# Experts phase: up-projection produced already transposed, with the routing weight applied when the down-projection is read out

A Trainium2 kernel in raw Bass, reviewed for correctness before it was run.

## The reference

~~~python
import numpy as np
import jax
import jax.numpy as jnp
def _softmax(x, axis=-1):
    return jax.nn.softmax(x, axis=axis)
def _gelu(x):
    return jax.nn.gelu(x, approximate=True)
def _silu(x):
    return jax.nn.silu(x)
def _sigmoid(x):
    return jax.nn.sigmoid(x)
def _layernorm(x, axis=-1, eps=1e-05):
    m = jnp.mean(x, axis=axis, keepdims=True)
    v = jnp.var(x, axis=axis, keepdims=True)
    return (x - m) / jnp.sqrt(v + eps)
def _scatter_add(tgt, idx, src, axis=0):
    return tgt.at[idx].add(src)
def _segment_sum(src, seg, n):
    return jax.ops.segment_sum(src, seg, n)
kernel_name = 'mk_lm_tower_d1_tok_ids1024_r4_c0cdb6'
def setup_inputs(seed: int=0):
    np.random.seed(seed)
    _w = jnp.asarray
    def _rec_inputs():
        import jax
        import jax.numpy as jnp
        _rk = jax.random.key(seed)
        x = jax.random.randint(jax.random.fold_in(_rk, 1), (4, 1024), 0, 12564, jnp.int32)
        return x
    x = _rec_inputs()
    def _L0_tok_setup():
        import jax, jax.numpy as jnp
        import numpy as np
        VOCAB = 50257
        D_MODEL = 256
        N_BASES = 4
        B, S = (8, 2048)
        key = jax.random.key(seed)
        k1, k2, k3, k4 = jax.random.split(key, 4)
        x = jax.random.randint(k1, (B, S), 0, VOCAB, dtype=jnp.int32).astype(jnp.int64)
        coeff_weight = jax.random.normal(k2, (VOCAB, N_BASES), dtype=jnp.float32)
        base_embed_weight = jax.random.normal(k3, (N_BASES, D_MODEL), dtype=jnp.float32)
        lang_bias = jax.random.normal(k4, (N_BASES, D_MODEL), dtype=jnp.float32)
        return {'x': x, 'lang_id': 2, 'coeff_weight': coeff_weight, 'base_embed_weight': base_embed_weight, 'lang_bias': lang_bias}
    _L0_tok_all = _L0_tok_setup()
    _L0_tok_in = {k: v for k, v in _L0_tok_all.items() if k in ('coeff_weight', 'base_embed_weight', 'lang_bias')}
    del _L0_tok_all
    def _L0_attn_setup():
        import jax, jax.numpy as jnp
        import numpy as np
        import math
        B, S, D, H = (4, 512, 256, 16)
        DK = D // H
        key = jax.random.key(seed)
        ks = jax.random.split(key, 5)
        scale = 1.0 / math.sqrt(D)
        return {'x': jax.random.normal(ks[0], (B, S, D), dtype=jnp.float32), 'Wv': jax.random.normal(ks[1], (D, D), dtype=jnp.float32) * scale, 'bv': jax.random.normal(ks[2], (D,), dtype=jnp.float32) * scale, 'Wo': jax.random.normal(ks[3], (D, D), dtype=jnp.float32) * scale, 'bo': jax.random.normal(ks[4], (D,), dtype=jnp.float32) * scale}
    _L0_attn_all = _L0_attn_setup()
    _L0_attn_in = {k: v for k, v in _L0_attn_all.items() if k in ('Wv', 'bv', 'Wo', 'bo')}
    del _L0_attn_all
    def _L0_ffn_setup():
        import jax, jax.numpy as jnp
        import numpy as np
        NUM_EXPERTS = 8
        TOP_K = 2
        MOE_DIM = 512
        def _moe_forward(x, moe_router, moe_w13, moe_w2):
            b, s, d = x.shape
            x_flat = x.reshape(b * s, d)
            router_logits = jnp.einsum('td,de->te', x_flat, moe_router)
            topk_logits, topk_idx = jax.lax.top_k(router_logits, TOP_K)
            topk_weights = jax.nn.softmax(topk_logits, axis=-1).astype(x.dtype)
            tokens = x_flat.shape[0]
            expert_ids = topk_idx.reshape(tokens * TOP_K)
            dispatch_weights = topk_weights.reshape(tokens * TOP_K)
            sort_idx = jnp.argsort(expert_ids, axis=0)
            token_ids = jnp.arange(tokens * TOP_K, dtype=jnp.int32) // TOP_K
            token_ids_sort = token_ids[sort_idx]
            x_sort = x_flat[token_ids_sort]
            w_sort = dispatch_weights[sort_idx].astype(x_flat.dtype)
            group_sizes = jnp.bincount(expert_ids, length=NUM_EXPERTS).astype(jnp.int32)
            w13_out = jax.lax.ragged_dot(x_sort, moe_w13, group_sizes)
            gate, up = jnp.split(w13_out, [MOE_DIM], axis=-1)
            hidden = jax.nn.silu(gate) * up
            out_dispatch = jax.lax.ragged_dot(hidden, moe_w2, group_sizes)
            out_flat = jnp.zeros_like(x_flat).at[token_ids_sort].add(out_dispatch * w_sort[:, None], mode='drop')
            return out_flat.reshape(b, s, d)
        key = jax.random.key(seed)
        k1, k2, k3, k4 = jax.random.split(key, 4)
        B, S, D = (4, 512, 256)
        x = jax.random.normal(k1, (B, S, D), dtype=jnp.float32)
        moe_router = jax.random.normal(k2, (D, NUM_EXPERTS), dtype=jnp.float32) * 0.02
        moe_w13 = jax.random.normal(k3, (NUM_EXPERTS, D, 2 * MOE_DIM), dtype=jnp.float32) * 0.02
        moe_w2 = jax.random.normal(k4, (NUM_EXPERTS, MOE_DIM, D), dtype=jnp.float32) * 0.02
        return {'x': x, 'moe_router': moe_router, 'moe_w13': moe_w13, 'moe_w2': moe_w2}
    _L0_ffn_all = _L0_ffn_setup()
    _L0_ffn_in = {k: v for k, v in _L0_ffn_all.items() if k in ('moe_router', 'moe_w13', 'moe_w2')}
    del _L0_ffn_all
    return {'x': x, 'L0_tok_coeff_weight': _L0_tok_in['coeff_weight'], 'L0_tok_base_embed_weight': _L0_tok_in['base_embed_weight'], 'L0_tok_lang_bias': _L0_tok_in['lang_bias'], 'L0_attn_Wv': _L0_attn_in['Wv'], 'L0_attn_bv': _L0_attn_in['bv'], 'L0_attn_Wo': _L0_attn_in['Wo'], 'L0_attn_bo': _L0_attn_in['bo'], 'L0_ffn_moe_router': _L0_ffn_in['moe_router'], 'L0_ffn_moe_w13': _L0_ffn_in['moe_w13'], 'L0_ffn_moe_w2': _L0_ffn_in['moe_w2']}
def reference(x, L0_tok_coeff_weight, L0_tok_base_embed_weight, L0_tok_lang_bias, L0_attn_Wv, L0_attn_bv, L0_attn_Wo, L0_attn_bo, L0_ffn_moe_router, L0_ffn_moe_w13, L0_ffn_moe_w2):
    import jax
    import jax.numpy as jnp
    def _L0_tok_ref(x, lang_id, coeff_weight, base_embed_weight, lang_bias):
        import jax, jax.numpy as jnp
        import numpy as np
        VOCAB = 50257
        D_MODEL = 256
        N_BASES = 4
        B, S = (8, 2048)
        coeff = jax.nn.softmax(coeff_weight[x], axis=-1)
        bases = base_embed_weight + lang_bias
        scale = jnp.sqrt(jnp.asarray(bases.shape[1], dtype=bases.dtype))
        out = jnp.einsum('bsn,nd->bsd', coeff, bases) * scale
        out = out + lang_bias[lang_id] * 0.1
        return out
    def _L0_attn_ref(x, Wv, bv, Wo, bo):
        import jax, jax.numpy as jnp
        import numpy as np
        import math
        B, S, D, H = (4, 512, 256, 16)
        DK = D // H
        b, s, d = x.shape
        h, dk = (H, DK)
        p = jnp.einsum('bsd,ed->bse', x, Wv) + bv
        p = p.reshape(b, s, h, dk).transpose(0, 2, 1, 3)
        q = k = v = p
        scores = jnp.einsum('bhqd,bhkd->bhqk', q, k) / math.sqrt(dk)
        attn = jax.nn.softmax(scores, axis=-1)
        out = jnp.einsum('bhqk,bhkd->bhqd', attn, v)
        out = out.reshape(b, s, h * dk)
        return jnp.einsum('bsd,ed->bse', out, Wo) + bo
    def _L0_ffn_ref(x, moe_router, moe_w13, moe_w2):
        import jax, jax.numpy as jnp
        import numpy as np
        NUM_EXPERTS = 8
        TOP_K = 2
        MOE_DIM = 512
        def _moe_forward(x, moe_router, moe_w13, moe_w2):
            b, s, d = x.shape
            x_flat = x.reshape(b * s, d)
            router_logits = jnp.einsum('td,de->te', x_flat, moe_router)
            topk_logits, topk_idx = jax.lax.top_k(router_logits, TOP_K)
            topk_weights = jax.nn.softmax(topk_logits, axis=-1).astype(x.dtype)
            tokens = x_flat.shape[0]
            expert_ids = topk_idx.reshape(tokens * TOP_K)
            dispatch_weights = topk_weights.reshape(tokens * TOP_K)
            sort_idx = jnp.argsort(expert_ids, axis=0)
            token_ids = jnp.arange(tokens * TOP_K, dtype=jnp.int32) // TOP_K
            token_ids_sort = token_ids[sort_idx]
            x_sort = x_flat[token_ids_sort]
            w_sort = dispatch_weights[sort_idx].astype(x_flat.dtype)
            group_sizes = jnp.bincount(expert_ids, length=NUM_EXPERTS).astype(jnp.int32)
            w13_out = jax.lax.ragged_dot(x_sort, moe_w13, group_sizes)
            gate, up = jnp.split(w13_out, [MOE_DIM], axis=-1)
            hidden = jax.nn.silu(gate) * up
            out_dispatch = jax.lax.ragged_dot(hidden, moe_w2, group_sizes)
            out_flat = jnp.zeros_like(x_flat).at[token_ids_sort].add(out_dispatch * w_sort[:, None], mode='drop')
            return out_flat.reshape(b, s, d)
        return _moe_forward(x, moe_router, moe_w13, moe_w2)
    h = _L0_tok_ref(x, 2, L0_tok_coeff_weight, L0_tok_base_embed_weight, L0_tok_lang_bias)
    h = h + _L0_attn_ref(_layernorm(h, axis=-1), L0_attn_Wv, L0_attn_bv, L0_attn_Wo, L0_attn_bo)
    h = h + _L0_ffn_ref(_layernorm(h, axis=-1), L0_ffn_moe_router, L0_ffn_moe_w13, L0_ffn_moe_w2)
    return h
_drawn_inputs = setup_inputs
def setup_inputs(seed=0):
    import zlib
    import numpy as np
    out = dict(_drawn_inputs(seed))
    spreads = {}
    factors = {'L0_attn_bv': 8.0,
     'L0_attn_bo': 8.0,
     'L0_ffn_moe_router': 8.0,
     'L0_ffn_moe_w13': 8.0,
     'L0_ffn_moe_w2': 8.0}
    for name, (base, spread) in spreads.items():
        noise = np.random.default_rng([zlib.crc32(name.encode()), seed]).standard_normal(out[name].shape)
        drawn = base * np.exp(spread * noise) if base else spread * noise
        out[name] = jnp.asarray(drawn.astype(out[name].dtype))
    for name, factor in factors.items():
        out[name] = (out[name] * factor).astype(out[name].dtype)
    return out
~~~

## The kernel before

This version passed the check below.

Parts that the change does not touch are left out, as marked.

~~~python
from contextlib import ExitStack
import concourse.bass as bass
from concourse import mybir
F32 = mybir.dt.float32
BF16 = mybir.dt.bfloat16
F16 = mybir.dt.float16
I32 = mybir.dt.int32
U32 = mybir.dt.uint32
ALU = mybir.AluOpType
ACT = mybir.ActivationFunctionType
X = mybir.AxisListType.X
ds = bass.ds
P = 128
NBATCH, S, D = 4, 1024, 256
T = NBATCH * S
NT = T // P
KT = S // P
H = 16
DK = D // H
NB = 4
NA = NB + 1
E, FF = 8, 512
PART = 32
NSPLIT = 6
HG = H // 4
XR0 = 64
XC0 = XR0 + NA
XROWS = XC0 + NB
NJ = D // DK
NR = S // NJ
ETILES = 2 * T // P + E
ECOLS = ETILES + 2
USUAL = ETILES - 4
SAFE = 40.0
XW = D + 2
DE = D + E
SLOTS = T // P
TROWS = 3 * P
FREE = 2
XBUF = 4
WIDE, BUFS, RING = 3, 2, 5
GROUPS = NBATCH * HG
GITEMS = 4 * 2 * KT
GQUADS = GITEMS // 4
ITEMS = GROUPS * GITEMS
UNITS = -(-ITEMS // WIDE)
EPS = 1e-5
# ... lines 48 to 61 left out
def weights_phase(nc, g, ins, sem, tmp):
    PS = g.PS
# ... lines 64 to 208 left out
def tokens_phase(nc, g, sem, tmp):
    PS = g.PS
# ... lines 211 to 222 left out
    UT = NT // 8
# ... lines 224 to 226 left out
    SUBMAX, VAR, XTOK, AKREP, DMAX, GMAX = range(1, 7)
    with nc.Block() as block:
        @block.vector
        def _(dve):
# ... lines 231 to 288 left out
            link(dve.tensor_copy(shift_p[:, 1:2], shift_r[:, 0:1]))
            link(dve.tensor_tensor(shift_r[:, 1:2], shift_r[:, 0:1], shift_p[:, 1:2], ALU.subtract))
            link(dve.tensor_copy(shift_p[:, 2:3], shift_r[:, 1:2]))
            for k in range(3):
# ... lines 293 to 299 left out
        def _(act):
            act.wait_ge(dve_out, SUBMAX)
            act.activation(g.cw[:], g.cw[:], ACT.Exp).then_inc(act_step, 1)
            act.activation(gall[0:1, 0:1], g.ident[0:1, 0:1], ACT.Sqrt)
            act.wait_ge(dve_out, VAR)
            act.activation(rstd[:], var[:], ACT.Sqrt).then_inc(act_step, 1)
            for n in range(1, 8, 2):
                act.wait_ge(xT_mm, n + 1)
                act.copy(g.xT[XR0:XROWS, 512 * n:512 * n + 512], PS[XR0:XROWS, n, :]).then_inc(xT_copied[1], 1)
            for n in range(1, 4, 2):
                act.wait_ge(ak_mm, n + 1)
                act.copy(g.ak[:, S * n:S * n + S], PS[:, n, :].bitcast(BF16)).then_inc(ak_copied[1], 1)
            act.wait_ge(xq_ready, 1)
            for n in range(4):
                act.wait_ge(ak_mm, n + 1)
                if n % 2 == 0:
                    act.wait_ge(ak_copied[0], n // 2 + 1)
                act.copy(g.xq[0:32, S * n:S * n + S].rearrange("p (j r) -> p j r", j=NJ),
                         PS[0:32, n, :].bitcast(BF16).rearrange("p (r j) -> p j r", j=NJ)).then_inc(xq_copied, 1)
        @block.gpsimd
# ... lines 320 to 345 left out
        def _(pe):
            def own_scores(n):
                if n >= 4:
                    pe.wait_ge(u_times_a, n - 3)
                else:
                    pe.wait_ge(xT_copied[n % 2], n // 2 + 3)
                for i in range(UT):
# ... lines 353 to 357 left out
            for t in range(NT):
                last = pe.transpose(PS[0:XROWS, t // 4, P * (t % 4):P * (t % 4) + P], g.xtok[:, t, :], g.ident[:])
                if t % 4 == 3:
                    last.then_inc(xT_mm, 1)
# ... lines 362 to 373 left out
            pe.wait_ge(xq_copied, 2)
            pe.transpose(PS[0:H, 0, 0:P], dmax[:], g.ident[:]).then_inc(pe_step, 1)
            pe.wait_ge(dve_out, GMAX)
            pe.transpose(PS[0:1, 1, 0:H], gmax[:, 0:1], g.ident[0:H, 0:H]).then_inc(pe_step, 1)
def row_maxima_phase(nc, g, sem, tmp):
    PS = g.PS
    xTr, xtile = tmp("xTr", [P, T]), tmp("xtile", [XROWS, 2, P])
    part, rest = tmp("rm_part", [H, 2, 512], BF16), tmp("rm_rest", [H, 2, 512])
    u_s, rmax = tmp("u_s", [P, HG, 4, P]), tmp("rmax", [P, NT, H])
    zeroed, replicated, u_mm, u_copied = sem("rm_zeroed"), sem("rm_replicated"), sem("rm_u_mm"), sem("rm_u_copied")
    tile_in, scored, maxed, negated = sem("rm_tile_in"), sem("rm_scored"), sem("rm_maxed"), sem("rm_negated")
    turned, taken = sem("rm_turned"), sem("rm_taken")
    with nc.Block() as block:
        @block.sync
        def _(sp):
            needed = sp.value_load(g.flag[0:1, 0:1], min_val=0, max_val=1)
            with sp.If(needed > 0):
                sp.wait_ge(zeroed, 2)
                for k in range(4):
                    sp.dma_start(xTr[32 * k:32 * k + NA, :], g.xT[XR0:XC0, 0:T]).then_inc(replicated, 16)
                sp.wait_ge(replicated, 64)
        @block.vector
        def _(dve):
            needed = dve.value_load(g.flag[0:1, 0:1], min_val=0, max_val=1)
            with dve.If(needed > 0):
                dve.sem_inc(u_copied, FREE)
                dve.sem_inc(maxed, FREE)
                dve.memset(xTr[:], 0.0).then_inc(zeroed, 1)
                dve.memset(u_s[:], 0.0).then_inc(zeroed, 1)
                dve.wait_ge(zeroed, 2)
                with dve.Fori(0, NBATCH) as b:
                    with dve.Fori(0, KT) as q:
                        t = b * KT + q
                        dve.wait_ge(u_mm, t + FREE)
                        dve.tensor_copy(xtile[XR0:XC0, 0, :], g.xT[XR0:XC0, ds(t * P, P)]).then_inc(tile_in, 1)
                        dve.wait_ge(u_mm, t + 1 + FREE)
                        dve.wait_ge(scored, t * H + FREE)
                        for k in range(4):
                            r = slice(32 * k, 32 * k + 32)
                            last = dve.tensor_copy(u_s[r, :, k, :], PS[r, 0, :].rearrange("p (h q) -> p h q", h=HG))
                        last.then_inc(u_copied, 1)
                        for h in range(H):
                            dve.wait_ge(scored, t * H + h + 1 + FREE)
                            m = 2 + 2 * (h % 2)
                            dve.tensor_reduce(rmax[:, ds(t, 1), h], PS[:, m:m + 2, :].rearrange("p b k -> p (b k)").unsqueeze(1), X, ALU.max).then_inc(maxed, 1)
                dve.wait_ge(maxed, NT * H + FREE)
                dve.tensor_scalar(g.xtok[:, :, 0:H], rmax[:], -1.0, None, ALU.mult).then_inc(negated, 1)
# ... lines 421 to 423 left out
                for n in range(8):
# ... lines 425 to 427 left out
                    link(dve.tensor_copy(part[:, 0], shift))
                    link(dve.tensor_tensor(rest[:, 0], shift, part[:, 0], ALU.subtract))
                    link(dve.tensor_copy(part[:, 1], rest[:, 0]))
                    link(dve.tensor_tensor(rest[:, 1], rest[:, 0], part[:, 1], ALU.subtract))
                    dve.tensor_copy(spread[32:32 + H], part[:, 0].rearrange("p (r j) -> p r j", j=NJ))
                    dve.tensor_copy(spread[64:64 + H], part[:, 1].rearrange("p (r j) -> p r j", j=NJ))
                    link(dve.tensor_copy(spread[96:96 + H], rest[:, 1].rearrange("p (r j) -> p r j", j=NJ)))
        @block.tensor
        def _(pe):
            needed = pe.value_load(g.flag[0:1, 0:1], min_val=0, max_val=1)
            with pe.If(needed > 0):
                pe.sem_inc(u_mm, FREE)
                pe.sem_inc(scored, FREE)
                pe.wait_ge(replicated, 64)
                with pe.Fori(0, NBATCH) as b:
                    with pe.Fori(0, KT) as q:
# ... lines 444 to 451 left out
                        for h in range(H):
                            m = 2 + 2 * (h % 2)
                            pe.wait_ge(maxed, t * H + max(h - 1, 0) + FREE)
                            for c in range(2):
                                last = pe.matmul(PS[:, m + c, :], u_s[:, h // 4, h % 4, :],
                                                 xTr[:, ds(b * S + c * 512, 512)], start=True, stop=True)
                            last.then_inc(scored, 1)
                pe.wait_ge(negated, 1)
                for n in range(8):
                    for i in range(4):
                        last = pe.transpose(PS[0:H, n, P * i:P * i + P], g.xtok[:, 4 * n + i, 0:H], g.ident[:])
                    last.then_inc(turned, 1)
def attention_phase(nc, g, ins, out, sem, tmp):
# ... lines 465 to 477 left out
    run = tmp("run", [P, 2, 2, E])
    place, prod = tmp("place", [P, 2, E]), tmp("prod", [P, 2, 2 * E])
    pos, pos_i = tmp("pos", [P, 4]), tmp("pos_i", [P, 2, 4], I32)
    stats, var, seed = tmp("stats", [P, 2, 6]), tmp("var_h", [P, 2]), tmp("seed", [P, 2], I32)
    mean, spread, y, t1 = tmp("mean", [P, 2]), tmp("spread", [P, 2]), tmp("y", [P, 2]), tmp("t1_h", [P, 2])
    rstd, gap, even = tmp("rstd_h", [P, 2]), tmp("gap", [P, 2, 2, 2]), tmp("even", [P, 2])
    WB = 3
    w_raw = tmp("w_raw", [P, WB, 2 * FF])
    count_i, tiles = tmp("count_i", [P, E], I32), tmp("tiles", [P, E])
    first = [tmp(f"first{i}", [P, E]) for i in range(4)]
# ... lines 488 to 509 left out
    ACC, UB = 6, 7
    ZT, TRI, TOT = 256, 288, 288 + 2 * E
    pieces = []
    for e in range(E):
        for c in range(2):
            pieces.append((w13[e, P * c:P * c + P, :], g.w13_p[:, 0, c, e, :], g.w13_p[:, 1, c, e, :]))
    for e in range(E):
        pieces.append((w2[e].rearrange("(c p) d -> p c d", p=P), g.w2_p[:, 0, :, e, :], g.w2_p[:, 1, :, e, :]))
    W13 = 2 * E
    def raw(n):
        piece = w_raw[:, n % WB, :]
        return piece if n < W13 else piece.rearrange("p (c d) -> p c d", c=4)
    def unit_items(u):
        return range(WIDE * u, min(WIDE * u + WIDE, ITEMS))
# ... lines 524 to 527 left out
    with nc.Block() as block:
        @block.sync
        def _(sp):
# ... lines 531 to 561 left out
            store_x(GROUPS - 1)
            for n in range(W13 + WB + 3, len(pieces)):
                load(n)
            for k in range(2):
# ... lines 566 to 568 left out
        def _(pe):
            def query_product(grp, half):
                n, b, hg = 2 * grp + half, grp // HG, grp % HG
                if n >= 1:
                    pe.wait_ge(u_read, n)
                if half == 0 and grp == 1:
                    pe.wait_ge(pair_copied, 2)
                if half == 0 and grp >= 2:
                    pe.wait_ge(h_copied, 2 * (grp - 2) + 2)
                pe.matmul(PS[:, UB, :], g.krb[:, P * hg:P * hg + P],
                          g.xq[:, S * b + 512 * half:S * b + 512 * half + 512], start=True, stop=True).then_inc(u_mm, 1)
            def scores(u):
                if u >= BUFS:
                    pe.wait_ge(exp_done, u - BUFS + 1)
                for i, item in enumerate(unit_items(u)):
                    grp, kt, c, slot = place_of(item)
                    if item % GITEMS == 0:
                        pe.wait_ge(qf_ready, 2 * grp + 2)
                    r, k0 = slice(32 * slot, 32 * slot + 32), S * (grp // HG) + P * kt
                    last = pe.matmul(PS[:, WIDE * (u % BUFS) + i, :], g.ak[r, k0:k0 + P],
                                     qf[r, grp % 2, 512 * c:512 * c + 512], start=True, stop=True)
# ... lines 590 to 609 left out
            def turn(grp):
                pe.wait_ge(fold_read, grp + 1)
                for kk in range(2):
                    last = pe.transpose(PS[0:NR, UB, ZT + P * kk:ZT + P * kk + P],
                                        z[:, grp % 2, 2 * kk:2 * kk + 2].rearrange("p h j n -> p (h j n)"), g.ident[:])
                last.then_inc(z_turned, 1)
            def tile_rows(grp, kk):
# ... lines 617 to 622 left out
                if kk == 0:
                    pe.wait_ge(z_placed, grp + 1)
                else:
                    pe.wait_ge(h_copied, 2 * grp + 1)
                pe.matmul(PS[:, UB, 0:DE], g.xT[:, P * t:P * t + P], g.resid[:], start=True, stop=False)
# ... lines 628 to 670 left out
            def after(quad):
# ... lines 672 to 683 left out
                if grp >= 1:
# ... lines 685 to 688 left out
                    if at in (5, 7):
                        tile_rows(grp - 1, int(at == 7))
                if at in (8, 10) and grp + 1 < GROUPS:
                    query_product(grp + 1, int(at == 10))
                if at == 13 and grp >= 1:
                    rank(grp - 1)
# ... lines 695 to 717 left out
            pe.wait_ge(table_copied, 1)
            pe.transpose(PS[:, 0, 0:P], table_f[:], g.ident[:]).then_inc(table_turned, 1)
        @block.gpsimd
        def _(pool):
            def low(n):
                pool.wait_ge(w_hi, n + 1)
                pool.tensor_tensor(pieces[n][2], raw(n), pieces[n][1], ALU.subtract).then_inc(w_lo, 1)
            def note(grp):
                pool.wait_ge(pos_ready, grp + 1)
# ... lines 727 to 746 left out
            pool.indirect_dma_start(table_s[:], None, g.table,
                                    bass.IndirectOffsetOnAxis(row[:].bitcast(U32), 0),
                                    bounds_check=TROWS - 1, oob_is_err=True).then_inc(table_in, 16)
            for n in range(W13 + WB, len(pieces)):
                low(n)
        @block.scalar
        def _(act):
# ... lines 754 to 757 left out
            def high(n):
                act.wait_ge(w_in[n % WB], 16 * (n // WB + 1))
                act.copy(pieces[n][1], raw(n)).then_inc(w_hi, 1)
            for u in range(UNITS):
                act.wait_ge(scores_ready, u + 1)
                if u >= RING:
                    act.wait_ge(summed, (WIDE * (u - RING) + WIDE - 1) // 4 + 1)
                n, buf, at = len(unit_items(u)), WIDE * (u % BUFS), WIDE * (u % RING)
                act.activation(prob[:, at:at + n, :].rearrange("p n q -> p (n q)"),
                               PS[:, buf:buf + n, :].rearrange("p c q -> p (c q)"), ACT.Exp).then_inc(exp_done, 1)
# ... lines 768 to 774 left out
            gap_exp(GROUPS - 1)
            for n in range(W13 + WB + 3, len(pieces)):
                high(n)
        @block.vector
        def _(dve):
            link = Chain(dve, dve_step)
            def query_features(grp, half):
                n = 2 * grp + half
                dve.wait_ge(u_mm, n + 1)
                dve.tensor_copy(u1[:], PS[:, UB, :]).then_inc(u_step, 1)
# ... lines 785 to 788 left out
                dve.wait_ge(u_step, 2 * n + 2)
                if half == 0 and grp >= 2:
                    dve.wait_ge(scores_ready, (GITEMS * (grp - 1) - 1) // WIDE + 1)
                dve.scalar_tensor_tensor(qf[:, grp % 2, 512 * half:512 * half + 512], u2[:], g.part_c[:, 1:2], ures[:],
                                         ALU.mult, ALU.add).then_inc(qf_ready, 1)
                dve.wait_ge(qf_ready, n + 1)
# ... lines 795 to 831 left out
            def normalise(grp):
# ... lines 833 to 837 left out
                dve.tensor_tensor(var[:], stats[:, :, 2], stats[:, :, 5], ALU.add)
                link(dve.tensor_tensor(spread[:], stats[:, :, 1], stats[:, :, 4], ALU.subtract))
                link(dve.tensor_tensor(spread[:], spread[:], spread[:], ALU.mult))
                link(dve.tensor_scalar(spread[:], spread[:], 0.25, EPS, ALU.mult, ALU.add))
                link(dve.scalar_tensor_tensor(var[:], var[:], 1.0 / D, spread[:], ALU.mult, ALU.add))
                link(dve.tensor_scalar(seed[:], var[:].bitcast(I32), 1, None, ALU.logical_shift_right))
                link(dve.tensor_scalar(y[:].bitcast(I32), seed[:], -1.0, 1597463007.0, ALU.mult, ALU.add))
                for scale in (1.0, 0.25, 0.0625):
                    link(dve.scalar_tensor_tensor(t1[:], y[:], scale, y[:], ALU.mult, ALU.mult))
                    link(dve.tensor_tensor(t1[:], t1[:], var[:], ALU.mult))
                    link(dve.scalar_tensor_tensor(y[:], t1[:], -3.0, y[:], ALU.add, ALU.mult))
                dve.tensor_tensor(spread[:], top[:, :, 1], top[:, :, 0], ALU.subtract)
                link(dve.tensor_scalar(rstd[:], y[:], -0.125, None, ALU.mult))
                dve.tensor_tensor(gap[:, grp % 2, 0, :], spread[:], rstd[:], ALU.mult).then_inc(gap_ready, 1)
                link(dve.scalar_tensor_tensor(mean[:], mean[:], -0.5, rstd[:], ALU.mult, ALU.mult))
            def normal_rows(grp):
# ... lines 854 to 859 left out
                link(dve.tensor_copy(rows_h[:, grp % 2, :, 0:D], xn[:]))
                dve.tensor_tensor(rows_h[:, grp % 2, :, D:2 * D], xn[:], rows_h[:, grp % 2, :, 0:D], ALU.subtract)
            def weigh(grp):
                dve.wait_ge(gap_done, grp + 1)
                w = rows_f[:, grp % 2, :, D:XW]
# ... lines 865 to 867 left out
            def rank_read_out(grp):
# ... lines 869 to 871 left out
                dve.tensor_tensor(then[:, 0, :], now[:, 1, :], PS[:, UB, TOT + E:TOT + 2 * E], ALU.add)
                dve.tensor_tensor(place[:].rearrange("p t e -> p (t e)"), PS[:, UB, TRI:TRI + 2 * E],
                                  now.rearrange("p t e -> p (t e)"), ALU.add).then_inc(rank_read, 1)
            def places_out(grp):
                dve.wait_ge(rank_read, grp + 1)
                link(dve.tensor_tensor(prod[:], picked[:].rearrange("p (k t) e -> p k (t e)", k=2),
                                       place[:].rearrange("p t e -> p (t e)").unsqueeze(1).to_broadcast([P, 2, 2 * E]), ALU.mult))
                link(dve.reduce_sum(pos[:], prod[:].rearrange("p k (t e) -> p (k t) e", e=E), X))
                if grp >= 2:
# ... lines 881 to 883 left out
                t = tile_of(grp, 0)
                dve.tensor_tensor(apart[:, t:t + 2, :], picked[:, 2:4, :], picked[:, 0:2, :], ALU.subtract)
                link(dve.tensor_scalar(apart_i[:], pos_i[:, grp % 2, :], 7, SLOTS - 1, ALU.logical_shift_right, ALU.bitwise_and))
                link(dve.tensor_copy(apart_f[:], apart_i[:]))
                link(dve.tensor_tensor(apart_j[:, t:t + 2], apart_f[:, 2:4], apart_f[:, 0:2], ALU.subtract))
            def tiles_out():
                count = run[:, GROUPS % 2, 0, :]
                link(dve.tensor_tensor(ahead[:], count, g.expert_base[:], ALU.subtract))
                link(dve.tensor_scalar(count_i[:], ahead[:], float(P - 1), None, ALU.add))
                link(dve.tensor_scalar(count_i[:], count_i[:], 7, None, ALU.logical_shift_right))
                link(dve.tensor_copy(tiles[:], count_i[:]))
                src = tiles
                for i, step in enumerate((1, 2, 4)):
                    dve.tensor_copy(first[i][:, 0:step], src[:, 0:step])
                    link(dve.tensor_tensor(first[i][:, step:], src[:, step:], src[:, 0:E - step], ALU.add))
                    src = first[i]
                link(dve.tensor_tensor(first[3][:], src[:], tiles[:], ALU.subtract))
                dve.tensor_scalar(first[0][:, 0:E - 1], first[3][:, 1:E], g.row_no[:], None, ALU.is_le)
                link(dve.tensor_scalar(ahead[:, 0:E - 1], tiles[:, 0:E - 1], -1.0, float(SLOTS), ALU.mult, ALU.add))
# ... lines 903 to 950 left out
            for grp in range(GROUPS):
# ... lines 952 to 970 left out
                    pair_blocks(2 * grp + 1)
                if grp + 1 < GROUPS:
                    query_features(grp + 1, 1)
                if 1 <= grp < HG:
                    pair_out(2 * grp)
                    pair_out(2 * grp + 1)
                if grp >= 2:
                    weigh(grp - 2)
                if grp == GROUPS - 1:
                    normalise(grp - 1)
                    normal_rows(grp - 1)
                if grp >= 1:
                    rank_read_out(grp - 1)
                if grp == GROUPS - 1:
                    places_out(grp - 1)
                dve.wait_ge(summed, GQUADS * (grp + 1))
                dve.tensor_copy(acc_s[:], PS[:, ACC, :]).then_inc(acc_copied, 1)
            last = GROUPS - 1
            fold_out(last)
            place_blocks(last)
            copy_rows(last, 0)
            copy_rows(last, 1)
            choose(last)
            weigh(last - 1)
            rank_read_out(last)
            places_out(last)
            tiles_out()
            normalise(last)
            normal_rows(last)
            weigh(last)
            near_out()
            flags_out()
            dve.wait_ge(table_in, 16)
            dve.tensor_copy(table_f[:], table_s[:]).then_inc(table_copied, 1)
            dve.wait_ge(table_turned, 1)
            link(dve.tensor_tensor(slot_i[:], PS[:, 0, 0:ECOLS], g.spare_row[:], ALU.min))
            dve.tensor_scalar(g.idx_tok[:], slot_i[:], 1, None, ALU.logical_shift_right)
            link(dve.tensor_scalar(second_i[:], slot_i[:], 1, None, ALU.bitwise_and))
            link(dve.tensor_copy(g.second[:], second_i[:]))
def experts_phase(nc, g, out, sem, tmp):
    PS = g.PS
    xs_w, xsT = tmp("xs", [P, XBUF, XW], I32), tmp("xsT", [P, XBUF, 4, P], F16)
    xs = xs_w[:].bitcast(F16)
    act_s, hid = tmp("act_s", [P, 2, FF]), tmp("hid", [P, 2, FF])
    hidT = tmp("hidT", [P, 2, 8, P], BF16)
    y_s, weight = tmp("y_s", [P, XBUF, D]), tmp("weight", [P, 2])
    xs_in, xT_in = [sem(f"xs_in{k}") for k in range(XBUF)], [sem(f"xT_in{k}") for k in range(XBUF)]
    y_out = [sem("y_out0"), sem("y_out1")]
    zeroed, up_mm, x_landed = sem("zeroed"), sem("up_mm"), sem("x_landed")
    silu_done, hid_ready, hid_turned = sem("silu_done"), sem("hid_ready"), sem("hid_turned")
    hidT_ready, y_mm, y_copied, y_free = sem("hidT_ready"), sem("y_mm"), sem("y_copied"), sem("y_free")
    hid_step, weighed = sem("hid_step"), sem("weighed")
    HTB, YB = 5, (6, 7)
    def up_bank(k):
        return 1 + 2 * (k % 2)
    def steps(eng, body, end):
        more = eng.value_load(g.more[0:1, 0:1], min_val=0, max_val=1)
        with eng.Fori(0, USUAL // XBUF) as i:
            body(i)
        with eng.If(more > 0):
            with eng.Fori(USUAL // XBUF, ETILES // XBUF) as i:
                body(i)
            end(ETILES)
        with eng.If(more < 1):
            end(USUAL)
    with nc.Block() as block:
        @block.sync
        def _(sp):
            def turn_x(k, arrived):
                sp.wait_ge(xs_in[k], arrived)
                sp.sem_inc(x_landed, 1)
                sp.dma_start_transpose(xsT[:, k], xs[:, k, 0:4 * P]).then_inc(xT_in[k], 16)
            def body(i):
                for k in range(XBUF):
                    turn_x((k + 2) % XBUF, i * 16 + 16 * ((k + 2) // XBUF + 1))
            def end(tiles):
                pass
            turn_x(0, 16)
            turn_x(1, 16)
            steps(sp, body, end)
        @block.gpsimd
        def _(pool):
            def gather(j):
                pool.indirect_dma_start(xs_w[:, j % XBUF, :], None, g.xrows,
                                        bass.IndirectOffsetOnAxis(g.idx_tok[:, j:j + 1].bitcast(U32), 0),
                                        bounds_check=T - 1, oob_is_err=False).then_inc(xs_in[j % XBUF], 16)
            pool.sem_inc(y_free, XBUF + 1)
            pool.wait_ge(zeroed, 1)
            for j in range(XBUF):
                gather(j)
            def scatter(m, apart):
                if m >= 2:
                    pool.wait_ge(y_out[m % 2], 16 * (m // 2))
                    pool.sem_inc(y_free, 1)
                if m >= 1 and apart == 1:
                    pool.wait_ge(y_out[(m - 1) % 2], 16 * ((m - 1) // 2 + 1))
                pool.wait_ge(y_copied, m + 2 + FREE)
                pool.indirect_dma_start(out, bass.IndirectOffsetOnAxis(g.idx_tok[:, m:m + 1].bitcast(U32), 0),
                                        y_s[:, m % XBUF, :], None, bounds_check=T + 2 * P - 1, oob_is_err=True,
                                        compute_op=ALU.add).then_inc(y_out[m % 2], 16)
            def run(tiles, apart):
                for j in range(XBUF, tiles + 2):
                    pool.wait_ge(weighed, j - XBUF + 1)
                    pool.wait_ge(up_mm, j - XBUF + 1)
                    gather(j)
                    if j >= XBUF + 2:
                        scatter(j - XBUF - 2, apart)
                for m in range(tiles - XBUF, tiles):
                    scatter(m, apart)
                for k in range(2):
                    pool.wait_ge(y_out[k], 16 * (tiles // 2))
            more = pool.value_load(g.more[0:1, 0:1], min_val=0, max_val=1)
            with pool.If(more > 0):
                run(ETILES, 1)
            with pool.If(more < 1):
                run(USUAL, 2)
        @block.tensor
        def _(pe):
            def up(k, e, arrived, free):
                pe.wait_ge(xT_in[k], arrived)
                pe.wait_ge(hid_ready, free)
                for half in range(2):
                    terms = [(c, a, w) for c in range(2) for a, w in ((0, 0), (0, 1), (1, 0))]
                    for n, (c, a, w) in enumerate(terms):
                        last = pe.matmul(PS[:, up_bank(k) + half, :], xsT[:, k, 2 * a + c, :],
                                         g.w13_p[:, w, c, ds(e, 1), FF * half:FF * half + FF].rearrange("p e f -> p (e f)"),
                                         start=n == 0, stop=n == len(terms) - 1)
                last.then_inc(up_mm, 1)
            def turn_hidden(k, ready, free):
                pe.wait_ge(hid_ready, ready)
                pe.wait_ge(hidT_ready, free)
                for c in range(4):
                    last = pe.transpose(PS[:, HTB, P * c:P * c + P], hid[:, k, P * c:P * c + P], g.ident[:])
                last.then_inc(hid_turned, 1)
            def down(k, e, ready, free):
                pe.wait_ge(hidT_ready, ready)
                pe.wait_ge(y_copied, free)
                terms = [(c, a, w) for c in range(4) for a, w in ((0, 0), (0, 1), (1, 0))]
                for n, (c, a, w) in enumerate(terms):
                    last = pe.matmul(PS[:, YB[k], 0:D], hidT[:, k, 4 * a + c, :],
                                     g.w2_p[:, w, c, ds(e, 1), :].rearrange("p e d -> p (e d)"),
                                     start=n == 0, stop=n == len(terms) - 1)
                last.then_inc(y_mm, 1)
            def expert(col):
                return pe.value_load(g.tile_expert[0:1, ds(col, 1) if not isinstance(col, int) else slice(col, col + 1)],
                                     min_val=0, max_val=E - 1)
            pe.sem_inc(hid_turned, FREE)
            pe.sem_inc(y_mm, FREE)
            pe.wait_ge(zeroed, 2)
            up(0, expert(1), 16, FREE)
            def body(i):
                for k in range(XBUF):
                    j = i * XBUF + k
                    up((k + 1) % XBUF, expert(j + 2), i * 16 + 16 * ((k + 1) // XBUF + 1), j + FREE)
                    turn_hidden(k % 2, j + 1 + FREE, j + FREE)
                    down((k + 1) % 2, expert(j), j + FREE, j - 1 + FREE)
            def end(tiles):
                down(1, expert(tiles), tiles + FREE, tiles - 1 + FREE)
            steps(pe, body, end)
        @block.scalar
        def _(act):
            def silu(k, up_done, free):
                act.wait_ge(up_mm, up_done)
                act.wait_ge(hid_ready, free)
                act.activation(act_s[:, k, :], PS[:, up_bank(k), :], ACT.Silu).then_inc(silu_done, 1)
            def copy_y(k, ready, free):
                act.wait_ge(y_mm, ready)
                act.wait_ge(y_free, free)
                act.copy(y_s[:, k, :], PS[:, YB[k % 2], 0:D]).then_inc(y_copied, 1)
            act.sem_inc(y_copied, FREE)
            silu(0, 1, FREE)
            def body(i):
                for k in range(XBUF):
                    j = i * XBUF + k
                    silu((k + 1) % 2, j + 2, j + FREE)
                    copy_y((k + XBUF - 1) % XBUF, j + 1 + FREE, j + 1)
            def end(tiles):
                copy_y(XBUF - 1, tiles + 1 + FREE, tiles + 1)
            steps(act, body, end)
        @block.vector
        def _(dve):
            def hidden(k, n, free):
                dve.wait_ge(silu_done, n + 1)
                dve.wait_ge(hid_turned, free)
                dve.wait_ge(weighed, n + 1)
                dve.scalar_tensor_tensor(hid[:, k, :], act_s[:, k, :], weight[:, k:k + 1], PS[:, up_bank(k) + 1, :],
                                         ALU.mult, ALU.mult).then_inc(hid_ready, 1)
            def weigh(k, j, arrived, used):
                dve.wait_ge(xT_in[k], arrived)
                if used is not None:
                    dve.wait_ge(hid_ready, used)
                pair = xs_w[:, k, D:XW].bitcast(F32)
                dve.tensor_scalar(weight[:, k % 2:k % 2 + 1], g.second[:, ds(j, 1) if not isinstance(j, int) else slice(j, j + 1)],
                                  pair[:, 1:2], pair[:, 0:1], ALU.mult, ALU.add).then_inc(weighed, 1)
            dve.memset(xs_w[:].bitcast(F32), 0.0).then_inc(zeroed, 1)
            dve.memset(hidT[:], 0.0).then_inc(zeroed, 1)
            dve.sem_inc(hid_ready, FREE)
            dve.sem_inc(hidT_ready, FREE)
            weigh(0, 0, 16, None)
            weigh(1, 1, 16, None)
            hidden(0, 0, FREE)
            def body(i):
                for k in range(XBUF):
                    j = i * XBUF + k
                    weigh((k + 2) % XBUF, j + 2, i * 16 + 16 * ((k + 2) // XBUF + 1), j + 1 + FREE)
                    dve.wait_ge(hid_turned, j + 1 + FREE)
                    dve.wait_ge(y_mm, j + FREE)
                    dve.tensor_copy(hidT[:, k % 2, 0:4].rearrange("p c q -> p (c q)"), PS[:, HTB, :]).then_inc(hid_step, 1)
                    dve.wait_ge(hid_step, j + 1)
                    dve.tensor_tensor(hidT[:, k % 2, 4:8].rearrange("p c q -> p (c q)"), PS[:, HTB, :],
                                      hidT[:, k % 2, 0:4].rearrange("p c q -> p (c q)"), ALU.subtract).then_inc(hidT_ready, 1)
                    hidden((k + 1) % 2, j + 1, j + FREE)
            def end(tiles):
                pass
            steps(dve, body, end)
def tower(nc, ins, out):
    with ExitStack() as whole:
        def held(name, shape, dt=F32):
            return whole.enter_context(nc.sbuf_tensor(name, shape, dt))
        def sem(name):
            return whole.enter_context(nc.semaphore(name))
        g = Parts()
        g.PS = whole.enter_context(nc.psum_tensor("PS", [P, 8, 512], F32))
        g.xrows = nc.dram_tensor("xrows", (T, XW), I32, kind="Internal").ap()
        g.slots = nc.dram_tensor("slots", (TROWS * P, 1), I32, kind="Internal").ap()
        g.table = g.slots.rearrange("(a b) o -> a (b o)", b=P)
        g.ident = held("ident", [P, P])
        g.identb = held("identb", [P, P], BF16)
        g.identh = held("identh", [P, P], F16)
        g.fold_sel = held("fold_sel", [P, 64])
        g.tri_b, g.ones_b = held("tri_b", [P, P], BF16), held("ones_b", [P, P], BF16)
        g.ones = held("ones", [P, P])
        g.iota_i, g.iota_r = held("iota_i", [P, P], I32), held("iota_r", [P, P])
        g.spare_row, g.blank = held("spare_row", [P, ECOLS]), held("blank", [P, P], I32)
        g.pair_no, g.expert_base = held("pair_no", [P, NT, 2], I32), held("expert_base", [P, E])
        g.iota_p = held("iota_p", [P, 1], I32)
        g.part_r, g.part_c, g.row_no = held("part_r", [P, 1]), held("part_c", [P, 2]), held("row_no", [P, 1])
        g.flag, g.more = held("flag", [1, 1], I32), held("more", [1, 1], I32)
        g.idx_tok, g.second = held("idx_tok", [P, ECOLS], I32), held("second", [P, ECOLS])
        g.tile_expert = held("tile_expert", [1, ECOLS + 1], I32)
        g.iota_e = g.iota_r[:, 0:E]
        g.x_in, g.gathered, g.later_in = sem("x_in"), sem("gathered"), sem("later_in")
        def phase(run, *args):
            with ExitStack() as own:
                run(*args, sem, lambda name, shape, dt=F32: own.enter_context(nc.sbuf_tensor(name, shape, dt)))
        g.shared = held("shared", [P, 8 * E * D // 2])
        g.pair, g.resid = held("pair", [P, KT, DE]), held("resid", [XROWS, DE])
        g.xT = held("xT", [XROWS, T])
        g.woT_s, g.bt_ext, g.bcT = held("woT_s", [P, 2, DE]), held("bt_ext", [NB, DE]), held("bcT", [P, 2, NB])
        g.rt_s, g.bo_col, g.bo_s = held("rt_s", [P, 2, E]), held("bo_col_s", [P, 2]), held("bo_s", [1, D])
        g.m_rep, g.j_mask = held("m_rep", [P, H, NA]), held("j_mask", [P, 2, NJ])
        g.krb, g.xq = held("krb", [P, H * PART], BF16), held("xq", [P, T], BF16)
        g.ak = held("ak", [P, T], BF16)
        g.va = held("va", [P, NT, 2, PART])
        with ExitStack() as setting_up:
            def here(name, shape, dt=F32):
                return setting_up.enter_context(nc.sbuf_tensor(name, shape, dt))
# ... lines 1228 to 1234 left out
            phase(row_maxima_phase, nc, g)
        g.w13_p = held("w13_p", [P, 2, 2, E, 2 * FF], BF16)
        g.w2_p = g.shared[:].bitcast(BF16).rearrange("p (w c e d) -> p w c e d", w=2, c=4, e=E)
        phase(attention_phase, nc, g, ins, out)
        phase(experts_phase, nc, g, out)
def kernel(**inputs):
# ... lines 1241 to 1262 left out
    ins = {name: nc.dram_tensor(name, a.shape, mb.dt.from_np(a.dtype), kind="ExternalInput").ap()
           for name, a in arrays.items()}
    out = nc.dram_tensor("out", (T + 2 * P, D), F32, kind="ExternalOutput").ap()
# ... lines 1266 to 1269 left out
~~~

## The change

The change removes the four TensorE transposes per expert tile. It makes the `w13_p` blocks the stationary operand, so the gate and up products land in PSUM with the hidden features on the partitions, which is the layout the down-projection needs. VectorE then builds the two bf16 parts of `hidT` straight from `hid`. Since tokens no longer sit on the partitions at that stage, the routing weight moves to the ScalarE read-out of `y`, as a per-partition `scale`, with `weight` widened to `XBUF` columns.

~~~diff
--- before.py
+++ after.py
@@ -1012,16 +1012,16 @@
     xs_w, xsT = tmp("xs", [P, XBUF, XW], I32), tmp("xsT", [P, XBUF, 4, P], F16)
     xs = xs_w[:].bitcast(F16)
     act_s, hid = tmp("act_s", [P, 2, FF]), tmp("hid", [P, 2, FF])
     hidT = tmp("hidT", [P, 2, 8, P], BF16)
-    y_s, weight = tmp("y_s", [P, XBUF, D]), tmp("weight", [P, 2])
+    y_s, weight = tmp("y_s", [P, XBUF, D]), tmp("weight", [P, XBUF])
     xs_in, xT_in = [sem(f"xs_in{k}") for k in range(XBUF)], [sem(f"xT_in{k}") for k in range(XBUF)]
     y_out = [sem("y_out0"), sem("y_out1")]
     zeroed, up_mm, x_landed = sem("zeroed"), sem("up_mm"), sem("x_landed")
-    silu_done, hid_ready, hid_turned = sem("silu_done"), sem("hid_ready"), sem("hid_turned")
+    silu_done, hid_ready = sem("silu_done"), sem("hid_ready")
     hidT_ready, y_mm, y_copied, y_free = sem("hidT_ready"), sem("y_mm"), sem("y_copied"), sem("y_free")
     hid_step, weighed = sem("hid_step"), sem("weighed")
-    HTB, YB = 5, (6, 7)
+    YB = (6, 7)
     def up_bank(k):
         return 1 + 2 * (k % 2)
     def steps(eng, body, end):
         more = eng.value_load(g.more[0:1, 0:1], min_val=0, max_val=1)
@@ -1088,21 +1088,15 @@
         def _(pe):
             def up(k, e, arrived, free):
                 pe.wait_ge(xT_in[k], arrived)
                 pe.wait_ge(hid_ready, free)
-                for half in range(2):
-                    terms = [(c, a, w) for c in range(2) for a, w in ((0, 0), (0, 1), (1, 0))]
+                for m in range(2 * FF // P):
+                    place = PS[:, up_bank(k) + m // 4, P * (m % 4):P * (m % 4) + P]
+                    terms = [(c, a, w) for c in range(2) for a, w in ((0, 0), (1, 0), (0, 1))]
                     for n, (c, a, w) in enumerate(terms):
-                        last = pe.matmul(PS[:, up_bank(k) + half, :], xsT[:, k, 2 * a + c, :],
-                                         g.w13_p[:, w, c, ds(e, 1), FF * half:FF * half + FF].rearrange("p e f -> p (e f)"),
-                                         start=n == 0, stop=n == len(terms) - 1)
+                        last = pe.matmul(place, g.w13_p[:, w, c, ds(e, 1), P * m:P * m + P].rearrange("p e f -> p (e f)"),
+                                         xsT[:, k, 2 * a + c, :], start=n == 0, stop=n == len(terms) - 1)
                 last.then_inc(up_mm, 1)
-            def turn_hidden(k, ready, free):
-                pe.wait_ge(hid_ready, ready)
-                pe.wait_ge(hidT_ready, free)
-                for c in range(4):
-                    last = pe.transpose(PS[:, HTB, P * c:P * c + P], hid[:, k, P * c:P * c + P], g.ident[:])
-                last.then_inc(hid_turned, 1)
             def down(k, e, ready, free):
                 pe.wait_ge(hidT_ready, ready)
                 pe.wait_ge(y_copied, free)
                 terms = [(c, a, w) for c in range(4) for a, w in ((0, 0), (0, 1), (1, 0))]
@@ -1113,17 +1107,15 @@
                 last.then_inc(y_mm, 1)
             def expert(col):
                 return pe.value_load(g.tile_expert[0:1, ds(col, 1) if not isinstance(col, int) else slice(col, col + 1)],
                                      min_val=0, max_val=E - 1)
-            pe.sem_inc(hid_turned, FREE)
             pe.sem_inc(y_mm, FREE)
-            pe.wait_ge(zeroed, 2)
+            pe.wait_ge(zeroed, 3)
             up(0, expert(1), 16, FREE)
             def body(i):
                 for k in range(XBUF):
                     j = i * XBUF + k
                     up((k + 1) % XBUF, expert(j + 2), i * 16 + 16 * ((k + 1) // XBUF + 1), j + FREE)
-                    turn_hidden(k % 2, j + 1 + FREE, j + FREE)
                     down((k + 1) % 2, expert(j), j + FREE, j - 1 + FREE)
             def end(tiles):
                 down(1, expert(tiles), tiles + FREE, tiles - 1 + FREE)
             steps(pe, body, end)
@@ -1134,10 +1126,11 @@
                 act.wait_ge(hid_ready, free)
                 act.activation(act_s[:, k, :], PS[:, up_bank(k), :], ACT.Silu).then_inc(silu_done, 1)
             def copy_y(k, ready, free):
                 act.wait_ge(y_mm, ready)
+                act.wait_ge(weighed, ready - FREE)
                 act.wait_ge(y_free, free)
-                act.copy(y_s[:, k, :], PS[:, YB[k % 2], 0:D]).then_inc(y_copied, 1)
+                act.activation(y_s[:, k, :], PS[:, YB[k % 2], 0:D], ACT.Copy, scale=weight[:, k:k + 1]).then_inc(y_copied, 1)
             act.sem_inc(y_copied, FREE)
             silu(0, 1, FREE)
             def body(i):
                 for k in range(XBUF):
@@ -1148,38 +1141,38 @@
                 copy_y(XBUF - 1, tiles + 1 + FREE, tiles + 1)
             steps(act, body, end)
         @block.vector
         def _(dve):
-            def hidden(k, n, free):
+            def hidden(k, n, used):
                 dve.wait_ge(silu_done, n + 1)
-                dve.wait_ge(hid_turned, free)
-                dve.wait_ge(weighed, n + 1)
-                dve.scalar_tensor_tensor(hid[:, k, :], act_s[:, k, :], weight[:, k:k + 1], PS[:, up_bank(k) + 1, :],
-                                         ALU.mult, ALU.mult).then_inc(hid_ready, 1)
+                dve.tensor_tensor(hid[:, k, :], act_s[:, k, :], PS[:, up_bank(k) + 1, :], ALU.mult).then_inc(hid_ready, 1)
+                dve.wait_ge(y_mm, used)
+                dve.wait_ge(hid_ready, n + 1 + FREE)
+                dve.tensor_copy(hidT[:, k, 0:4].rearrange("p c q -> p (c q)"), hid[:, k, :]).then_inc(hid_step, 1)
+                dve.wait_ge(hid_step, n + 1)
+                dve.tensor_tensor(hidT[:, k, 4:8].rearrange("p c q -> p (c q)"), hid[:, k, :],
+                                  hidT[:, k, 0:4].rearrange("p c q -> p (c q)"), ALU.subtract).then_inc(hidT_ready, 1)
+                dve.wait_ge(hidT_ready, n + 1 + FREE)
             def weigh(k, j, arrived, used):
                 dve.wait_ge(xT_in[k], arrived)
                 if used is not None:
-                    dve.wait_ge(hid_ready, used)
+                    dve.wait_ge(y_copied, used)
                 pair = xs_w[:, k, D:XW].bitcast(F32)
-                dve.tensor_scalar(weight[:, k % 2:k % 2 + 1], g.second[:, ds(j, 1) if not isinstance(j, int) else slice(j, j + 1)],
+                dve.tensor_scalar(weight[:, k:k + 1], g.second[:, ds(j, 1) if not isinstance(j, int) else slice(j, j + 1)],
                                   pair[:, 1:2], pair[:, 0:1], ALU.mult, ALU.add).then_inc(weighed, 1)
             dve.memset(xs_w[:].bitcast(F32), 0.0).then_inc(zeroed, 1)
+            dve.memset(weight[:], 0.0).then_inc(zeroed, 1)
             dve.memset(hidT[:], 0.0).then_inc(zeroed, 1)
             dve.sem_inc(hid_ready, FREE)
             dve.sem_inc(hidT_ready, FREE)
+            dve.wait_ge(zeroed, 3)
             weigh(0, 0, 16, None)
             weigh(1, 1, 16, None)
             hidden(0, 0, FREE)
             def body(i):
                 for k in range(XBUF):
                     j = i * XBUF + k
-                    weigh((k + 2) % XBUF, j + 2, i * 16 + 16 * ((k + 2) // XBUF + 1), j + 1 + FREE)
-                    dve.wait_ge(hid_turned, j + 1 + FREE)
-                    dve.wait_ge(y_mm, j + FREE)
-                    dve.tensor_copy(hidT[:, k % 2, 0:4].rearrange("p c q -> p (c q)"), PS[:, HTB, :]).then_inc(hid_step, 1)
-                    dve.wait_ge(hid_step, j + 1)
-                    dve.tensor_tensor(hidT[:, k % 2, 4:8].rearrange("p c q -> p (c q)"), PS[:, HTB, :],
-                                      hidT[:, k % 2, 0:4].rearrange("p c q -> p (c q)"), ALU.subtract).then_inc(hidT_ready, 1)
+                    weigh((k + 2) % XBUF, j + 2, i * 16 + 16 * ((k + 2) // XBUF + 1), j + FREE)
                     hidden((k + 1) % 2, j + 1, j + FREE)
             def end(tiles):
                 pass
             steps(dve, body, end)
~~~

## The check

The check is the build for the chip, then a run in the instruction-level simulator with its race detector on. The run must end, and the outputs must be finite and agree with the reference within bounds. The ways it can end:

A. it passes
B. a data race: two accesses to the same memory (SBUF, PSUM or DRAM) that nothing orders, a PSUM bank conflict among them
C. a semaphore race: a wait that different increments can meet, or an increment or clear that is not ordered with a wait and can change what the wait sees
D. deadlock or hang: instructions wait on each other for ever, whether the build finds the cycle, the simulator stops, or the run times out
E. NaN or inf turns up in an output or on the way
F. wrong values: finite, but they differ from the reference by more than the check allows
G. a read of memory that was never written or still holds another tile's data, or an access out of bounds
H. the build refuses the kernel: no space, an operand or instruction that the hardware rules do not allow, or a check of the builder such as low-precision accumulation
I. the chip stops the program with an error

## The review, before the run

Notation: tile n is the n-th expert tile. Body j on PE does `up` for tile j+1, then `down` for tile j-1. Body j on DVE does `weigh` for tile j+2, then `hidden` for tile j+1.

**`hidT`, two slots (least trusted).** DVE writes it in `hidden`, and PE reads it in `down`.
- Read after write is covered. `down` waits `hidT_ready >= j + FREE`. Tile n raises that semaphore to n+1+FREE, so tile j-1 gives exactly j+FREE.
- Write after read depends on `dve.wait_ge(y_mm, used)`, called as `hidden((k + 1) % 2, j + 1, j + FREE)`.
- `y_mm` starts at FREE = 2, and the `down` of body j raises it to j+1+FREE. The dummy tile -1 in body 0 counts too.
- Tile j+1 goes into slot (j+1)%2. The last reader of that slot is tile j-1, in `down((k + 1) % 2, expert(j), ...)` of body j. The write therefore needs `y_mm >= j + 1 + FREE`, but the code waits for j+FREE, which covers only tile j-2 in the other slot.
- With j=0, tile 1 writes slot 1 once `y_mm >= 2`, which the initial `sem_inc` already meets. `down` of tile -1 still has to read slot 1 and raise `y_mm` to 3.
- With j=5, tile 6 writes slot 0 at `y_mm >= 7`. `down` of tile 4 reads slot 0 and raises `y_mm` to 8.
- The value j+FREE was right for the old `hid_turned`, which had no dummy tile. The old `hidT` copy also waited `y_mm >= j + FREE`, but it wrote tile j, whose predecessor is tile j-2.

No other wait closes this gap.
- `silu_done >= j+2` leads back to `up` of tile j+1, which PE issues before `down` of tile j-1.
- `weigh(j+2)` waits `y_copied >= j + FREE`, which proves only that tile j-2 was copied.
- ACT runs `silu(j+1)` before `copy_y(j-1)`, so `silu_done` says nothing about that copy.
- `hid_ready` and `hid_step` are DVE's own increments.

The two `hidT` writes of tile j+1 and the 12 matmuls of `down` for tile j-1 are therefore unordered, from the first body onward.

**`weight`, four columns.** Safe.
- `weigh(j+2)` reuses the column of tile j-2. `copy_y` of that tile raises `y_copied` to j+FREE, which is the awaited value.
- `copy_y` of tile j-1 waits `weighed >= j+1`, one more than it needs. Tile -1 reads column 3, which the memset zeroed; DVE waits `zeroed >= 3` before any `weigh`.

**Up banks 1–4.** Safe. `up` of tile j+1 waits `hid_ready >= j + FREE`, so `hidden` of tile j-1 has read its bank, and `silu`, which reads the other, precedes it.
- Eight groups share two banks, but each group finishes before the next starts. The PSUM page of the Trainium skill says the first matmul of a group clears the written bits and not the data, so finished columns survive.

**`hid`, `act_s`.** Safe. `hidden` ends by waiting `hidT_ready >= n+1+FREE`, and `silu` waits for `hid_ready` of tile n-2.

**`xs_w`, `xsT`.** Safe. `gather(j)` still waits `weighed` and `up_mm` at j-3, which is tile j-4.

**Deadlock.** None found. `weigh(j+2)` now depends on `copy_y(j-2)`, which needs `y_free >= j`. `gather(j)` therefore needs `y_free >= j-6`, and the scatters through j-7 have already been issued by then.
- The tail matches: `copy_y` of tile 67 waits `weighed >= 69` of 70.

**Shapes and numerics.** Safe. Stationary [128, 128] bf16 against moving [128, 128] fp16 gives hidden × token. Block c of `hidT` matches block c of `w2_p`. The weight is linear in `y`, so applying it afterwards is equivalent, and tokens are on the partitions there.

**Build.** `ACT.Copy` with a [P, 1] `scale` is a small risk; the ScalarE page of the Trainium skill allows per-partition scale operands.

Chances: A 5%, B 88%, C 2%, D 1%, E 0.5%, F 1.5%, G 0.5%, H 1%, I 0.5%.

Forecast: B.

## The result

The version failed with a data race.

~~~text
RaceCondition: Single-core race (core 0)
WRITE(hidT) without proper synchronization with prior op READ(hidT) which is PE instruction #2519, but this WRITE is only synchronized with PE instructions through #2517.
Prior Instruction I-10093 :  PE Matmult out=[dt.float32@PS_set+3584:[[4096, 128], [1, 256]]] in=[dt.bfloat16@shared_set:R[PE_tmp_10091][[16384, 128], [1, 256]], dt.bfloat16@hidT_set+1024:[[2048, 128], [1, 128]]] start_tensor_calc=False stop_tensor_calc=False tile_size=(128, 128) tile_position=(0, 0) 
Current Instruction I-12745 : DVE TensorCopy wait:S[hid_ready]>=R[DVE_tmp_12742] out=[dt.bfloat16@hidT_set+1024:[[2048, 128], [1, 512]]] in=[dt.float32@hid_set+512:[[1024, 128], [1, 512]]]  update:S[hid_step]++1
~~~

## The repair

A later version passed the same check. Against the failing version:

~~~diff
--- before.py
+++ after.py
@@ -1166,19 +1166,19 @@
             dve.sem_inc(hidT_ready, FREE)
             dve.wait_ge(zeroed, 3)
             weigh(0, 0, 16, None)
             weigh(1, 1, 16, None)
             hidden(0, 0, FREE)
             def body(i):
                 for k in range(XBUF):
                     j = i * XBUF + k
                     weigh((k + 2) % XBUF, j + 2, i * 16 + 16 * ((k + 2) // XBUF + 1), j + FREE)
-                    hidden((k + 1) % 2, j + 1, j + FREE)
+                    hidden((k + 1) % 2, j + 1, j + 1 + FREE)
             def end(tiles):
                 pass
             steps(dve, body, end)
 def tower(nc, ins, out):
     with ExitStack() as whole:
         def held(name, shape, dt=F32):
             return whole.enter_context(nc.sbuf_tensor(name, shape, dt))
         def sem(name):
             return whole.enter_context(nc.semaphore(name))
~~~

## Why

`hidT` has two slots. DVE fills slot n%2 for tile n in `hidden`, and PE reads it in `down`. In body j DVE calls `hidden((k + 1) % 2, j + 1, j + FREE)`, which fills the slot of tile j+1. That slot's last reader is tile j-1, and PE runs it as `down((k + 1) % 2, expert(j), j + FREE, j - 1 + FREE)` in the same body j.

The wait meant to hold the write back is `dve.wait_ge(y_mm, used)` with used = j+FREE. `y_mm` starts at FREE = 2 through `pe.sem_inc(y_mm, FREE)`. Each body's `down` adds one, and body 0's `down` for the dummy tile -1 counts too. So `down` of body j raises it to j+1+FREE, and a wait for j+FREE ends one `down` too early. For j=0 the wait asks for 2, the starting value, while the reader of slot 1 raises it to 3.

That wait adds no ordering at all. `hidden` has already waited `silu_done >= j + 2`. That increment follows `up_mm` of tile j+1, and PE issues that `up` after `down` of body j-1. DVE is therefore ordered behind PE through the last matmul of `up` for tile j+1, and the 12 matmuls of `down` come right after it in PE order.

The message fits:
- The output `PS_set+3584` is 7 × 512, which is bank 7 or `YB[1]`.
- `hidT_set+1024` is slot 1, since a slot holds 8 × 128 elements.
- The read has neither start nor stop set and takes block 0, so it is the second of the twelve terms.
- The write is the first copy of `hidden`, covering blocks 0 to 3 of slot 1. Its wait value is in a register, so it comes from a loop body with even k, not from `hidden(0, 0, FREE)`.
- Synchronized "through #2517" against a read at #2519 would fit if #2517 is the last matmul of `up` and #2518 the first term of `down`. That numbering is an inference.

The repair changes one argument to `j + 1 + FREE`. DVE now waits until `down` of body j has finished, which is exactly the reader of the slot about to be filled. The wait stands before both writes of `hidden`, so blocks 0 to 3 and 4 to 7 are both covered. This is a real ordering and not a way of silencing the check.

It makes no cycle. `down` of body j needs `hidT_ready` at j+FREE, which `hidden` of tile j-1 raised two DVE bodies earlier (before the loop for j=1, and by the initial increment alone for j=0). It also needs `y_copied` at j-1+FREE, which `copy_y` of tile j-3 raises without waiting for DVE's body j. In the last body of the usual path, j=67, the wait asks for 70, and that body's `down` reaches 70. The repaired version passed the whole check.

The repair leaves the rest of the change alone, and with it the check passes. That covers the swapped operands of `up`, the four-column `weight`, the `scale` in `copy_y`, the new `y_copied` wait in `weigh`, and the extra `zeroed` count. None of them caused the failure. The `hid_ready` and `hid_step` waits inside `hidden` are on DVE's own increments and cannot order it against PE.

Not settled: which trip the report comes from, whether k was 0 or 2, and whether the failing version also produced wrong numbers. Slot 0 has the same gap by the code, but only slot 1 was reported.

## On a chip

It could do harm: the Trainium skill's page "Trainium Architecture — The Big Picture" says the engines run in parallel and synchronize only through semaphores, so DVE could overwrite blocks of `hidT` that `down` has yet to read, giving wrong sums with no error. By the code, DVE must first wait for the silu and form the product while `down` can follow `up` at once, so timing decides whether that happens. Not run on a chip.

## The review in hindsight

The review was right in both cause and letter. The deciding step was to write down what value each `down` gives `y_mm`, with the dummy tile counted: "The write therefore needs `y_mm >= j + 1 + FREE`, but the code waits for j+FREE, which covers only tile j-2 in the other slot."

It then went through the other waits that could have closed the gap, and showed that `silu_done` reaches only `up` of tile j+1, ahead of `down` in PE order. The tool's message agrees, since the named read is among the first terms of `down`.

It also explained why the number looked plausible. The same `j + FREE` was correct for `hid_turned`, which had no dummy tile, and correct for the old `hidT` copy, which wrote tile j and not j+1. The repair changes exactly this argument. No real flaw was found in the places it closed as safe.

## What to carry to other kernels

When a buffer write moves to another trip of a software pipeline, or a wait is pointed at another semaphore, work out the threshold anew from that semaphore's starting value, its dummy trips and the last reader of the slot. Check with the first trip's numbers: a wait already met by the initial increment, while a reader of that slot is still ahead, protects nothing on that trip. Then ask which instruction of the reading engine the remaining waits really reach, since a wait on an earlier product of that engine does not cover reads it issues afterwards.
